# A change to a kernel

A Trainium2 kernel in raw Bass. Each change is traced through the code before it is run; then its result is given, and at the end why.

## The inputs

From the reference program:

~~~python
kernel_name = 'mk_vit_tower_cls_d1_tok_img1024_r4_669928'
~~~

The reference program's inputs, by name, type and shape:

~~~text
x: float32 [32, 256, 256, 1]
cls_tok: float32 [1, 1, 256]
L0_tok_Wa: float32 [1024, 1]
L0_tok_ba: float32 [1]
L0_tok_Wd1: float32 [3072, 3]
L0_tok_bd1: float32 [3]
L0_tok_Wd2: float32 [12288, 3]
L0_tok_bd2: float32 [3]
L0_tok_Wd3: float32 [49152, 3]
L0_tok_bd3: float32 [3]
L0_attn_R: float32 [256, 256]
L0_ffn_gate_w: float32 [8, 256]
L0_ffn_ln_gamma: float32 [256]
L0_ffn_ln_beta: float32 [256]
L0_ffn_fc1s: float32 [8, 1024, 256]
L0_ffn_b1s: float32 [8, 1024]
L0_ffn_fc2s: float32 [8, 256, 1024]
L0_ffn_b2s: float32 [8, 256]
~~~

## The kernel

This version passes the check below. Parts that the changes do not touch are left out, as marked.

~~~python
from contextlib import ExitStack
import concourse.bass as bass
from concourse import mybir
ALU = mybir.AluOpType
ACT = mybir.ActivationFunctionType
AX_X = mybir.AxisListType.X
F32 = mybir.dt.float32
F32R = mybir.dt.float32r
BF16 = mybir.dt.bfloat16
F16 = mybir.dt.float16
I32 = mybir.dt.int32
P = 128
NB = 32
# ... lines 14 to 16 left out
NT = 257
NE = 8
NF = 1024
KTOK = NB * NT // NE
# ... lines 21 to 30 left out
ROUNDS = 12
# ... lines 32 to 34 left out
for _name, _n in [("sign", 3), ("rep1", 2 * P), ("rep2", P), ("rep3", 2 * P), ("ident", P), ("same", P), ("before", P), ("causal", P),
                  ("slot", 9), ("batch", 1), ("diag", CG), ("pick", NJ), ("fold", P), ("mixed", 4 * CG), ("blocks", P),
                  ("owner", 5), ("levels", 5 * ROUNDS + 3)]:
# ... lines 38 to 41 left out
def build_program(nc, x, cls_tok, Wa, ba, Wd1, bd1, Wd2, bd2, Wd3, bd3, R, gate_w, gate_wT, gamma, beta,
                  fc1T, b1, fc2T, b2, b2T, const, out, debug=None):
    ctx = ExitStack()
    with ctx:
# ... lines 46 to 49 left out
        rows = nc.dram_tensor("rows", [NB * NT, DG], F32).ap()
        out_rows = out.rearrange("b t d -> (b t) d")
        bank = [ctx.enter_context(nc.psum_tensor(f"bank{i}", [P, 512], F32)) for i in range(8)]
# ... lines 53 to 68 left out
        bet = sb("bet", [P, 2])
# ... lines 70 to 78 left out
        V = sb("V", [P, 2, NT])
        ge = sb("ge", [P, 2, NT])
        eq = sb("eq", [P, 2, NT])
        sc = sb("sc", [P, 2, NT])
        one = sb("one", [P, NT])
# ... lines 84 to 96 left out
        mm2 = sb("mm2", [P, 2])
        cgt = sb("cgt", [P, 2])
        need = sb("need", [P, 2])
        tot = sb("tot", [P, 2])
        beg = sb("beg", [P, 2])
        fin = sb("fin", [P, 2])
        begM = sb("begM", [P, 5, 2])
        finM = sb("finM", [P, 5, 2])
        TB = sb("TB", [P, 2, NT + 3], BF16)
# ... lines 106 to 110 left out
        jk = sb("jk", [P, NT], BF16)
# ... lines 112 to 122 left out
        sgn = [bank[0][:, 0:NT], bank[6][:, 0:NT], bank[7][:, 0:NT], jk[:, :]]
        levelp = bank[5][:, 0:5 * ROUNDS + 3]
# ... lines 125 to 157 left out
        ET = [sb(f"ET{i}", [P, 2, NT]) for i in range(2)]
        GT = [sb(f"GT{i}", [P, 2, NE + NT]) for i in range(2)]
# ... lines 160 to 162 left out
        ST = [sb(f"ST{i}", [P, 16]) for i in range(2)]
# ... lines 164 to 183 left out
        junk = cyp
        cst8 = sb("cst8", [P, 24])
        cbn = sb("cbn", [P, 6])
        cpw = sb("cpw", [P, 4])
        cgl = sb("cgl", [P, NE])
        phase.close()
        WH = [[ctx.enter_context(nc.sbuf_tensor(f"w{l}{'hl'[i]}{eh}", [P, k, n], F32R)) for i in range(2)]
              for l, k, n in ((1, 2, NF), (2, 8, D)) for eh in range(2)]
        w1s, w2s = WH[0:2], WH[2:4]
        hT = [[ctx.enter_context(nc.sbuf_tensor(f"h{'hl'[i]}{p}", [P, 8, 384], F32R)) for i in range(2)]
              for p in range(2)]
        raw = ctx.enter_context(nc.sbuf_tensor("raw", [P, 2 * NF], F32))
        yT = [[ctx.enter_context(nc.sbuf_tensor(f"y{'hl'[i]}{p}", [P, 2, 384], F32R)) for i in range(2)]
              for p in range(2)]
        oT = ctx.enter_context(nc.sbuf_tensor("oT", [P, 2, TAIL_W], F32))
        ob = [ctx.enter_context(nc.sbuf_tensor(f"ob{i}", [P, D], F32)) for i in range(3)]
        yg = [ctx.enter_context(nc.sbuf_tensor(f"yg{i}", [P, 9, DG], F32)) for i in range(2)]
        names = """ld_first ld_const ld_x0 ld_x1 ld_x2 ld_x3 ld_par ld_band0 ld_band1 ld_band2 ld_band3 ld_bias ld_cls cvt wp wp_part wp_v rep lg_mm lg_m lg_r z_mm z_c z_e bw_t bw_c w8_mm w8 wide
# ... lines 202 to 208 stand in the diff
            if not isinstance(count, int) or count > 0:
                eng.wait_ge(s[name], count)
        def apart(eng):
            eng.nop(nofuse=True)
        LAG = 5
        UNROLL = 4
        W0, W1 = NE + 129, NE + NT
        KEYS = ((NE, W0), (W0 + NE, W0 + W1))
        class Step:
            def __init__(self, i, k):
                self.n, self.p, self.r = i * UNROLL + k, k % 2, k % 4
                self.h = i * (UNROLL // 2) + k // 2
                self.i, self.k = i, k
            def plus(self, d):
                return Step(self.i, self.k + d)
            def back(self, d):
                return Step(self.i, self.k - d)
        def spread_blocks(ops, m):
            blocks = OB[:, bass.ds(m.n, 1), :].rearrange("p b (g k) -> p (b g) k", k=CG)
# ... lines 228 to 244 left out
        class Job:
            def __init__(self, el, k):
                self.k, self.el, self.eh, self.c = k % 6, el + k // 6, k // 3 % 2, k % 3
                self.q, self.j, self.p = self.el * 2 + self.eh, el * 6 + k, k % 2
                self.e = self.q
                self.half, self.group = (self.q // 4, self.q % 4) if isinstance(self.q, int) else (1, self.q - 4)
                self.q_next = not (isinstance(self.q, int) and self.q == NE - 1)
                self.t0, self.t1 = CHUNKS[self.c]
                self.by_tokens = self.c < 2 or not self.q_next
                self.w = sum(SLOTS[self.t0:self.t1])
        def scaled_by_act(job):
            return isinstance(job.j, int) and job.j <= 4
        def place_bank(job, t):
            return bank[6 + t % 2] if isinstance(job.q, int) and job.q == 0 else bank[7]
        def at_job(job, j):
            return job and isinstance(job.j, int) and job.j == j
# ... lines 261 to 277 left out
        def jobs(eng, emit):
            def one(el, k):
# ... lines 280 to 285 left out
                emit(Job(el, k - 1) if k or not isinstance(el, int) or el else None, Job(el, k),
                     Job(el, k + 1) if not last or k < 5 else None,
                     [(Job(el, f), t) for f, t in tiles if not last])
# ... lines 289 to 295 left out
            emit(Job(3, 5), None, None, [])
        block = ctx.enter_context(nc.Block())
        @block.sync
        def _(sp):
# ... lines 300 to 321 left out
            sp.dma_start(bet[:, :], beta).then_inc(s["ld_par"], 16)
# ... lines 323 to 341 left out
            def weights(el, eh, layer):
# ... lines 343 to 348 left out
                if layer:
                    after(sp, "oadd", (q - 1) * 6)
# ... lines 351 to 355 left out
            sp.wait_ge(s["gt_v"], 2)
            for h in range(NH):
                sp.dma_start(vt[:, :, h, :], GL[:, :, h, :]).then_inc(s["vt_st"], 16)
# ... lines 359 to 368 left out
        def _(po):
# ... lines 370 to 376 left out
            def columns(m):
# ... lines 378 to 383 left out
                g.tensor_tensor(dst[:, :, 128:256].rearrange("p h (g c) -> p h g c", c=CG // 2), x0, x1, ALU.subtract)
                po.wait_ge(s["xc_l"], m.n + 1)
                g.tensor_tensor(dst[:, :, 0:64], L1[:, :, 0::2], L1[:, :, 1::2], ALU.add)
                g.tensor_tensor(dst[:, :, 64:128], L1[:, :, 0::2], L1[:, :, 1::2], ALU.subtract).then_inc(s["xc"], 1)
# ... lines 388 to 435 left out
            def low(eh, q, layer, half):
                hi, lo = (w1s, w2s)[layer][eh]
                po.wait_ge(s["whi"], (q * 2 + layer) * 2 + half + 1)
                rest = g.tensor_tensor(flat(lo, half), raw[:, half * NF:(half + 1) * NF], flat(hi, half), ALU.subtract)
                rest.then_inc(s[f"wlo{half}"], 1)
            po.wait_ge(s["gt_v"], 2)
            for layer in range(2):
                for half in range(2):
                    po.wait_ge(s[f"wld{half}"], (layer + 1) * 16)
                    g.tensor_copy(flat((w1s, w2s)[layer][0][0], half), raw[:, half * NF:(half + 1) * NF])\
                        .then_inc(s["whi"], 1)
                    low(0, 0, layer, half)
            tok = bass.IndirectOffsetOnAxis
            def gather(job, t):
                eh, m = job.eh, SLOTS[t]
                po.wait_ge(s["ixd"], job.q * 9 + t + 1)
# ... lines 452 to 455 left out
            def keep_index(job):
# ... lines 457 to 460 left out
                elif job.q == 1:
                    po.wait_ge(s["ixd"], 2 * 9)
                elif job.q == 1:
                    po.wait_ge(s["ixd"], 2 * 9)
                apart(po)
                g.tensor_copy(sidx[eh][:, 0:8], idx[eh][:, 0:8])
                g.tensor_copy(sidx[eh][0:SLOTS[8], 8:9], idx[eh][0:SLOTS[8], 8:9]).then_inc(s["idc"], 1)
            def scatter(job, t):
                m = SLOTS[t]
                po.wait_ge(s["omul"], job.q * 9 + t + 1)
                if t == 0:
                    po.wait_ge(s["idc"], job.q + 1)
# ... lines 473 to 482 left out
            po.wait_ge(s["vt_st"], 32)
            for t in range(9):
                gather(Job(0, 0), t)
            keep_index(Job(0, 0))
            def emit(prev, cur, nxt, _tiles):
                split = nxt and cur.q_next and cur.c != 1
                far = Job(cur.el, cur.k + 2) if cur and (cur.q_next or cur.c == 0) else None
# ... lines 490 to 495 left out
                for u in range(3):
                    if split and u < 2:
# ... lines 498 to 503 left out
                if cur and cur.c == 1 and cur.q_next:
                    keep_index(Job(cur.el, cur.k + 2))
            jobs(po, emit)
        @block.scalar
        def _(act):
# ... lines 509 to 513 left out
            A = nc.scalar
            for h in range(NH):
                for n, levels in enumerate(((1, 3), (2,))):
                    act.wait_ge(s["rep"], 2 * h + n + 1)
                    for lv in levels:
                        last = A.activation(bsum[h][lv], RB[h][lv][1], ACT.Copy)
                    last.then_inc(s["wp_v"], 1)
            def mix_exp(i):
                act.wait_ge(s["z_c"], 3 * i + 3)
                A.activation(z2[:, i, 1:NJ], z2[:, i, 1:NJ], ACT.Exp)
                A.activation(z2[:, i, 0:1], zz[:, i, 0:1], ACT.Exp, scale=-1.0).then_inc(s["z_e"], 1)
            mix_exp(0)
            def mix_table(i):
                act.wait_ge(s["w8_mm"], i + 1)
                A.activation(OB[:, i * HB:(i + 1) * HB, :].rearrange("p b k -> p (b k)"), ZP[:, :], ACT.Copy)\
                    .then_inc(s["w8"], 1)
            mix_table(0)
            def base_rows(m, h):
                if h == 0:
                    after(act, f"base_st{m.p}", m.h * 16)
                half = A.activation(Bs[m.p][:, h, :], H1[m.r][:, h, :], ACT.Identity,
                                    bias=N6[1 - m.p][:, 2 + h:3 + h], scale=O1[1 - m.p][:, h:h + 1])
                if h == 1:
                    half.then_inc(s["base"], 1)
            def emit(t, _nxt, _a, b, c, d, _e, m):
                if isinstance(t.n, int) and t.n == EARLY + 8:
                    act.wait_ge(s["gt_c"], 6)
                    A.activation(GM[:, 0:EARLY, :, :], GL[:, 0:EARLY, :, :], ACT.Tanh).then_inc(s["gt_t"], 1)
                if isinstance(t.n, int) and t.n == 2:
                    act.wait_ge(s["cls_d"], 3)
                    A.activation(cgl[:, :], cgl[:, :], ACT.Tanh).then_inc(s["cls_a"], 1)
# ... lines 545 to 547 left out
                if c:
                    after(act, "sm", c.n - 1)
                    act.wait_ge(s["et"], c.n + 1)
                    A.activation(ET[c.p][:, :, 1:NT], Tb[:, :].rearrange("p (c t) -> p c t", c=2), ACT.Copy)\
                        .then_inc(s["et_ev"], 1)
                if d:
# ... lines 554 to 557 left out
                    A.activation(Pr[d.p][:, 0:129], Sb[:, KEYS[0][0]:KEYS[0][1]], ACT.Exp, bias=nmx[d.p][:, 0:1],
                                 accum_out=rsm[d.p][:, 0:1])
                    A.activation(Pr[d.p][:, 129:386], Sb[:, KEYS[1][0]:KEYS[1][1]], ACT.Exp, bias=nmx[d.p][:, 1:2],
# ... lines 561 to 563 left out
                    A.activation(TEG[:, bass.ds(d.n, 1), :, :].rearrange("p b h e -> p (b h) e"), Ex[d.r][:, :, D:DG],
                                 ACT.Copy).then_inc(s["teg"], 1)
# ... lines 566 to 568 left out
                if d:
                    after(act, "av", d.n - 1)
                    act.wait_ge(s["pt"], d.n + 1)
                    A.activation(PTS[d.p][:, :], Pb[:, 0:384], ACT.Copy).then_inc(s["pt_ev"], 1)
                if old:
                    base_rows(old, 1)
                if c:
                    act.wait_ge(s["er"], c.n + 1)
                    A.activation(GT[c.p][:, :, NE + 1:], Rb[:, :].rearrange("p (c t) -> p c t", c=2), ACT.Copy)\
                        .then_inc(s["er_ev"], 1)
                if b:
                    after(act, "av", b.n - 3)
                    act.wait_ge(s["nrm"], t.n + 1)
                    for h in range(NH):
                        last = A.activation(Ex[b.r][:, h, 0:D], hc[b.r][:, h, :], ACT.Identity,
                                            bias=N6[t.p][:, h:h + 1], scale=ST[t.p][:, 8 + h:9 + h])
                    last.then_inc(s["hcE"], 1)
                if m:
                    after(act, f"yp_st{m.p}", m.h * 16)
                    act.wait_ge(s["nrm"], t.n + 1)
                    for h in range(NH):
                        last = A.activation(Yp[m.p][:, h, :], H1[m.r][:, h, :], ACT.Identity,
                                            bias=N6[t.p][:, 4 + h:5 + h], scale=ST[t.p][:, 12 + h:13 + h])
                    last.then_inc(s["yp"], 1)
                if isinstance(t.n, int) and t.n == 4:
                    mix_table(1)
            steps(act, emit)
            for h in range(NH):
                base_rows(Step(0, NB - 1), h)
            act.wait_ge(s["pt"], NB)
            act.wait_ge(s["pt_ev"], NB)
            A.activation(levelp, cst("levels"), ACT.Copy).then_inc(s["levels"], 1)
            def high(eh, q, layer, half):
                hi = (w1s, w2s)[layer][eh][0]
                act.wait_ge(s[f"wld{half}"], (q * 2 + layer + 1) * 16)
                A.activation(flat(hi, half), raw[:, half * NF:(half + 1) * NF], ACT.Copy).then_inc(s["whi"], 1)
# ... lines 605 to 611 stand in the diff
                    act.wait_ge(s["yr"], job.j * 2 + d + 1)
                    A.activation(yT[job.p][0][:, d, 0:job.w], bank[2 + d][:, 0:job.w], ACT.Copy).then_inc(s["yhi"], 1)
            act.wait_ge(s["gt_c"], 12)
            A.activation(GM[:, EARLY:NB, :, :], GL[:, EARLY:NB, :, :], ACT.Tanh).then_inc(s["gt_t"], 1)
            A.activation(gelu0[:, :], GM[:, 0, 0, 0:1], ACT.Gelu_apprx_tanh)
            act.wait_ge(s["v_set"], 1)
            for r in range(ROUNDS):
                for eh in range(2):
                    after(act, f"try{eh}", r)
                    for j, k in enumerate((1, 3)):
                        tried = T4[eh][r % 2] if r else cst("levels")
                        with nc.allow_low_precision(reason="sums of 257 signs are exact in 16 bits"):
# ... lines 624 to 629 stand in the diff
                act.wait_ge(s["hmm"], n)
                apart(act)
                A.activation(h[:, 0:cur.w], h[:, 0:cur.w], ACT.Gelu_apprx_tanh,
                             bias=b1s[:, bass.ds(cur.e, 1), f]).then_inc(s["hact"], 1)
                act.wait_ge(s["hact"], n)
                A.activation(hT[cur.p][0][:, f, 0:cur.w], h[:, 0:cur.w], ACT.Copy).then_inc(s["hhi"], 1)
            def weighed(prev, t):
                m = SLOTS[t]
                if prev.by_tokens:
                    act.wait_ge(s["oadd"], prev.q * 6 + t + 1)
                    src = ot[t % 2][0:m, :]
                else:
                    act.wait_ge(s["obk"], prev.q + 1)
                    src = back_bank(t)[0:m, :]
                after(act, f"scat{t % 3}", (prev.q * 3 + t // 3) * 16)
                apart(act)
                A.activation(ob[t % 3][0:m, :], src, ACT.Copy,
                             scale=yg[prev.eh][0:m, t, bass.ds(prev.e + D, 1)]).then_inc(s["omul"], 1)
            def emit(prev, cur, nxt, _tiles):
# ... lines 649 to 661 left out
            high_rows(Job(0, 0))
            jobs(act, emit)
        @block.tensor
        def _(pe):
# ... lines 666 to 739 left out
            def keys(c, e):
                for j in range(2):
                    last = T.matmul(Rb[:, e * D:(e + 1) * D], Rw[:, j, e * P:(e + 1) * P], ET[c.p][:, j, 1:NT],
# ... lines 743 to 812 left out
            pe.wait_ge(s["vsp_t"], 2)
            for h in range(NH):
                for eh in range(2):
                    q = 2 * h + eh
                    last = T.transpose(bank[0][:, q * P:(q + 1) * P],
                                       GV[:, h, eh, :, :].rearrange("p e b -> p (e b)"), ident)
            last.then_inc(s["vsp"], 1)
            for r in range(ROUNDS):
                for eh in range(2):
                    after(pe, f"pass{eh}", r - 1)
                    total = bank[1 + 2 * eh + r % 2]
                    T.matmul(total[:, 0:3], cst("same"), kcol[:, 0:3], start=True, stop=False)
                    pe.wait_ge(s[f"by_v{eh}"], r + 1)
                    T.matmul(total[:, 2:3], sameh[:, :], cnd[eh][:, 0:1], start=False, stop=False)
                    pe.wait_ge(s[f"by_a{eh}"], r + 1)
                    T.matmul(total[:, 0:2], samen[:, :], cna[eh][:, :], start=False, stop=True).then_inc(s[f"thr{eh}"], 1)
            for eh in range(2):
                pe.wait_ge(s[f"pass{eh}"], ROUNDS - 1)
                total = bank[1 + 2 * eh + ROUNDS % 2]
# ... lines 832 to 839 stand in the diff
                T.matmul(total[:, 1:2], cst("before"), tot[:, half:half + 1], start=True, stop=True).then_inc(s["tk_mm"], 1)
# ... lines 841 to 848 stand in the diff
                if t == 0:
                    pe.wait_ge(s["oh_first" if split else "ohd"], job.q + 1)
                if t == 3 and split:
                    pe.wait_ge(s["ohd"], 1)
                after(pe, "smc", n - 1 if isinstance(job.q, int) and job.q == 0 else n)
                T.matmul(place_bank(job, t)[0:m, 0:NT + 3], oh[:, t * P:t * P + m], TB[:, job.half, :], start=True,
                         stop=True).then_inc(s["smm"], 1)
            def turn(job):
                after(pe, "yt", job.j * 2)
                if at_job(job, 3):
                    pe.wait_ge(s["tk_read"], 2)
                if at_job(job, 4):
                    pe.wait_ge(s["tc"], 2)
                pe.wait_ge(s[f"gat{job.eh}{job.c}"], 48 * (job.el + 1))
                for d in range(2):
                    for t in range(job.t0, job.t1):
                        m, at = SLOTS[t], (t - job.t0) * P
                        last = T.transpose(bank[2 + d][:, at:at + m], yg[job.eh][0:m, t, d * P:(d + 1) * P],
                                           ident[0:m, 0:m])
                    last.then_inc(s["yt_t"], 1)
            def first(cur, f):
                after(pe, "hlo", cur.j * 8 + f - 2)
                if f == 2 and isinstance(cur.j, int) and cur.j == 0:
                    pe.wait_ge(s["smc"], 9)
                for n, (d, i, k) in enumerate((d, i, k) for d in range(2) for i, k in PARTS):
                    if f == 0 and n % 3 == 0:
                        pe.wait_ge(s["yt"], cur.j * 2 + d + 1)
                    last = T.matmul(Lb[ring(cur, f)][:, 0:cur.w], w1s[cur.eh][i][:, d, f * P:(f + 1) * P],
                                    yT[cur.p][k][:, d, 0:cur.w], start=(n == 0), stop=(n == 5))
                last.then_inc(s["hmm"], 1)
            def token_term(prev, u, n):
                t, (f, i, k) = prev.t0 + u, TERMS[n]
                at = u * P
                if n == 0:
                    after(pe, "oadd", prev.q * 6 + t - 1)
                    if t < 2:
                        after(pe, "omul", prev.q * 9)
                if u == 0 and n % 3 == 0:
                    pe.wait_ge(s["hlo"], prev.j * 8 + f + 1)
                mm = T.matmul(bank[4 + t % 2][:, 0:D], hT[prev.p][i][:, f, at:at + P], w2s[prev.eh][k][:, f, :],
                              start=(n == 0), stop=(n == 23))
                if n == 23:
                    mm.then_inc(s["om"], 1)
            def tail_term(prev, d, n):
                f, i, k = TERMS[n]
                if n == 0:
                    after(pe, "oadd", prev.q * 6 + 5 + d)
                if d == 0 and n % 3 == 0:
                    pe.wait_ge(s["hlo"], prev.j * 8 + f + 1)
                mm = T.matmul(bank[4 + d][:, 0:TAIL_W], w2s[prev.eh][i][:, f, d * P:(d + 1) * P],
                              hT[prev.p][k][:, f, 0:TAIL_W], start=(n == 0), stop=(n == 23))
                if n == 23:
                    mm.then_inc(s["omt"], 1)
            def tail_back(prev):
                pe.wait_ge(s["oev"], prev.q * 2 + 2)
                for d in range(2):
                    for t in range(prev.t0, prev.t1):
                        m, at = SLOTS[t], (t - prev.t0) * P
                        last = T.transpose(back_bank(t)[0:m, d * P:(d + 1) * P], oT[:, d, at:at + m], ident)
                last.then_inc(s["obk"], 1)
            def emit(prev, cur, nxt, tiles):
                if cur:
                    if cur.c == 0:
                        for half in range(2):
                            pe.wait_ge(s[f"wlo{half}"], cur.q * 2 + 1)
# ... lines 914 to 919 stand in the diff
                                pe.wait_ge(s[f"wlo{half}"], prev.q * 2 + 2)
                        for u, n in second(prev, f):
                            (token_term if prev.by_tokens else tail_term)(prev, u, n)
                        if not prev.by_tokens and f == BACK_AT:
                            tail_back(prev)
                    if nxt and f == TURN_AT:
                        turn(nxt)
                    for tile in spread(tiles, f, 8):
                        place(*tile)
                    if at_job(cur, 1) and f == 7:
                        pe.wait_ge(s["yt"], nxt.j * 2 + 2)
                        asked(1, bank[3])
                    if at_job(cur, 2) and f == 7:
# ... lines 933 to 939 stand in the diff
            jobs(pe, emit)
        @block.vector
        def _(dve):
            v = nc.vector
            dve.wait_ge(s["ld_first"], 16)
            parts = [0]
            def weights_as_image(lv, h):
                B, sign = RB[h][lv], cst("sign")[:, lv - 1:lv]
                bs = bsum[h][lv]
                v.scalar_tensor_tensor(out=bs, in0=B[2], scalar=sign, in1=bs, op0=ALU.mult, op1=ALU.add)\
                    .then_inc(s["wp_part"], 1)
                parts[0] += 1
                dve.wait_ge(s["wp_part"], parts[0])
                j0 = 1 + 3 * (3 - lv)
                dst = WP[:, h, :, j0:j0 + 3].rearrange("p (x s u) j -> p x s u j", x=D >> lv, s=2)
                for q, op in ((0, ALU.add), (1, ALU.subtract)):
                    for u in range(1 << (lv - 1)):
                        last = v.scalar_tensor_tensor(out=dst[:, :, q, u, :], in0=B[0].rearrange("p (x j) -> p x j", j=3),
                                                      scalar=sign, in1=bs.rearrange("p (x j) -> p x j", j=3),
# ... lines 959 to 973 left out
            v.memset(kcol[:, 0:2], 4.0 * NT - 8.0 * (KTOK - 0.5) / NB)
# ... lines 975 to 978 left out
            def link(ins):
                k[0] += 1
                ins.then_inc(s["cls_t2"], 1)
                dve.wait_ge(s["cls_t2"], k[0])
            s["cls_t2"] = sem("cls_chain")
            link(v.bn_stats(cbn[:, :], clsb[:, :]))
            link(v.bn_aggr(cst8[:, 0:2], cbn[:, :]))
# ... lines 986 to 988 left out
            link(v.tensor_scalar(CX[:, 0:D], clsb[:, :], cst8[:, 0:1], cst8[:, 3:4], ALU.subtract, ALU.mult))
            for e in range(NE):
                last = v.tensor_tensor_reduce(out=junk[:, :], in0=CX[:, 0:D], in1=gwb[:, e, :], scale=1.0, scalar=0.0,
                                              op0=ALU.mult, op1=ALU.add, accum_out=CX[:, D + e:D + e + 1])
                last = link(last)
            link(v.tensor_tensor(ch[:, 0:D], clsb[:, :], CX[:, 0:D], ALU.add))
            v.tensor_copy(junk[:, 0:1], CX[:, 0:1]).then_inc(s["cls_t"], 1)
            def cls_logits(e0, e1):
                for e in range(e0, e1):
                    link(v.tensor_tensor_reduce(out=junk[:, :], in0=ch[:, 0:D], in1=gwb[:, e, :], scale=1.0, scalar=0.0,
                                                op0=ALU.mult, op1=ALU.add, accum_out=ch[:, D + e:D + e + 1]))
            def cls_stats():
                link(v.bn_stats(cbn[:, :], ch[:, 0:D]))
                link(v.bn_aggr(cst8[:, 4:6], cbn[:, :]))
                v.tensor_scalar(cpw[:, 0:1], cst8[:, 5:6], EPS, None, ALU.add)
                v.tensor_scalar(cpw[:, 1:2], cst8[:, 5:6], 1.0 + EPS, EPS * EPS, ALU.mult, ALU.add).then_inc(s["cls_d"], 1)
            def cls_rows():
                dve.wait_ge(s["cls_p"], 2)
                link(v.tensor_scalar(cyp[:, :], ch[:, 0:D], cst8[:, 4:5], cpw[:, 2:3], ALU.subtract, ALU.mult))
                v.tensor_tensor(cbs[:, :], cyp[:, :], ch[:, 0:D], ALU.add)
                link(v.tensor_scalar(cgl[:, :], sg[:, :], cst8[:, 4:5], None, ALU.mult))
                link(v.tensor_tensor(cgl[:, :], ch[:, D:DG], cgl[:, :], ALU.subtract))
                link(v.tensor_scalar(cgl[:, :], cgl[:, :], cpw[:, 2:3], None, ALU.mult))
                v.tensor_scalar(cyp[:, :], ch[:, 0:D], cst8[:, 4:5], cpw[:, 3:4], ALU.subtract, ALU.mult)\
# ... lines 1013 to 1032 left out
            def mix_in(i):
# ... lines 1034 to 1038 left out
                v.tensor_tensor(three(z2[:, i, 1:NJ]), three(zz[:, i, 1:NJ]),
                                mx3[:, i, :].unsqueeze(2).to_broadcast([HB, 3, 3]), ALU.subtract).then_inc(s["z_c"], 1)
            def mix_out(i):
                dve.wait_ge(s["z_e"], i + 1)
                v.tensor_reduce(mx3[:, i, :], three(z2[:, i, 1:NJ]), AX_X, ALU.add)
                link(v.tensor_scalar(ba1[:, i:i + 1], z2[:, i, 0:1], 1.0, None, ALU.add))
                v.reciprocal(mx3[:, i, :], mx3[:, i, :])
                link(v.reciprocal(ba1[:, i:i + 1], ba1[:, i:i + 1]))
# ... lines 1047 to 1078 left out
            def gate_terms(b0, b1, n):
                im = slice(b0, b1)
                v.tensor_scalar(sd0[:, im, :], col(b0, b1, 1, 4, 2, 1), EPS, None, ALU.add)
                v.tensor_tensor(dm[:, im, :], col(b0, b1, 0, 4, 2, 1), col(b0, b1, 4, 8, 2), ALU.subtract)
                v.tensor_tensor(GL[:, im, :, :], TUG[:, im, :, :], wide(col(b0, b1, 14, 16), b0, b1), ALU.mult)\
                    .then_inc(s["gt_c"], 1)
                dve.wait_ge(s["gt_c"], n + 1)
                v.tensor_tensor(sd0[:, im, :], sd0[:, im, :], col(b0, b1, 8, 10, 1, 1), ALU.mult).then_inc(s["gt_c"], 1)
# ... lines 1087 to 1089 left out
                dve.wait_ge(s["gt_c"], n + 2)
                v.tensor_tensor(TEG[:, im, :, :], TEG[:, im, :, :], wide(sd0[:, im, :], b0, b1), ALU.mult)\
                    .then_inc(s["gt_c"], 1)
            def gate_sums(b0, b1, n):
                im = slice(b0, b1)
                dve.wait_ge(s["gt_c"], n + 3)
                v.tensor_tensor(GL[:, im, :, :], GL[:, im, :, :], TEG[:, im, :, :], ALU.add).then_inc(s["gt_c"], 1)
                dve.wait_ge(s["gt_c"], n + 4)
                v.tensor_tensor(GL[:, im, :, :], GL[:, im, :, :], GM[:, im, :, :], ALU.add).then_inc(s["gt_c"], 1)
            def gate_scaled(b0, b1, n):
                im = slice(b0, b1)
                dve.wait_ge(s["gt_c"], n + 5)
                v.tensor_tensor(GL[:, im, :, :], GL[:, im, :, :], wide(col(b0, b1, 10, 12), b0, b1), ALU.mult)\
                    .then_inc(s["gt_c"], 1)
            def gate_values(b0, b1, n):
                dve.wait_ge(s["gt_t"], n)
# ... lines 1106 to 1108 left out
                last.then_inc(s["vsp_t"], 1)
            def emit(t, _nxt, a, _b, c, d, _e, _m):
# ... lines 1111 to 1127 left out
                if a:
# ... lines 1129 to 1133 left out
                    v.tensor_tensor(I1[:, :, 1::2], I2[:, :, :], Z[:, :, 64:128], ALU.subtract).then_inc(s["inv"], 1)
                    dve.wait_ge(s["inv"], a.n + 1)
                    v.tensor_tensor(hc[a.r][:, :, 0::2], I1[:, :, :], Z[:, :, 128:256], ALU.add)
                    v.tensor_tensor(hc[a.r][:, :, 1::2], I1[:, :, :], Z[:, :, 128:256], ALU.subtract).then_inc(s["q"], 1)
# ... lines 1138 to 1208 left out
            for h in range(NH):
                v.tensor_scalar(GL[:, :, h, :], GM[:, :, h, :], 1.0, 0.5, ALU.add, ALU.mult).then_inc(s["gt_v"], 1)
            dve.wait_ge(s["vsp"], 1)
            last = v.tensor_copy(V[:, :, 1:NT].rearrange("p a (h t) -> p a h t", h=NH),
                                 bank[0][:, :].rearrange("p (h a t) -> p a h t", h=NH, a=2))
            last.then_inc(s["v_set"], 1)
            dve.wait_ge(s["v_set"], 1)
            def level(r):
                return levelp[:, 4 * r:4 * r + 4]
            def distance(r):
                return levelp[:, 4 * ROUNDS + r:4 * ROUNDS + r + 1]
            def tries(r, eh):
                return T4[eh][r % 2] if r else cst("levels")
            def count(r, eh):
# ... lines 1223 to 1225 left out
                if r < ROUNDS - 1:
                    v.tensor_scalar(N4[eh][:, :], level(r + 1), tries(r, eh)[:, 0:1], None, ALU.add)\
                        .then_inc(s[f"next{eh}"], 1)
            def thresholds_passed(r, eh, n):
                dve.wait_ge(s[f"thr{eh}"], r + 1)
                v.tensor_scalar(pas[:, 0:n], bank[1 + 2 * eh + r % 2][:, 0:n], 0.0, None, ALU.is_ge, ALU.add,
                                accum_out=passed[eh][:, :]).then_inc(s[f"pass{eh}"], 1)
                dve.wait_ge(s[f"pass{eh}"], r + 1)
# ... lines 1234 to 1239 left out
            def last_places(eh):
                thresholds_passed(ROUNDS - 1, eh, 3)
                v.scalar_tensor_tensor(out=Tl[:, eh:eh + 1], in0=distance(ROUNDS - 1), scalar=passed[eh][:, :],
                                       in1=tries(ROUNDS - 1, eh)[:, 0:1], op0=ALU.mult, op1=ALU.add)\
                    .then_inc(s[f"tlo{eh}"], 1)
                dve.wait_ge(s[f"tlo{eh}"], 1)
                v.tensor_scalar(T2[eh][:, :], levelp[:, 5 * ROUNDS:5 * ROUNDS + 2], Tl[:, eh:eh + 1], None, ALU.add)\
                    .then_inc(s[f"tlo{eh}"], 1)
                dve.wait_ge(s[f"tlo{eh}"], 2)
                for k in range(2):
                    last = v.tensor_scalar((ge, eq)[k][:, eh, :], V[:, eh, :], T2[eh][:, k:k + 1], None, ALU.is_ge, ALU.add,
                                           accum_out=cnd[eh][:, k:k + 1])
                last.then_inc(s[f"by_v{eh}"], 1)
            def found(eh):
                thresholds_passed(ROUNDS, eh, 2)
                v.scalar_tensor_tensor(out=Tf[:, eh:eh + 1], in0=levelp[:, 5 * ROUNDS + 2:5 * ROUNDS + 3],
                                       scalar=passed[eh][:, :], in1=Tl[:, eh:eh + 1], op0=ALU.mult, op1=ALU.add)\
                    .then_inc(s[f"tf{eh}"], 1)
            dve.wait_ge(s["levels"], 1)
            for eh in range(2):
                count(0, eh)
            for r in range(ROUNDS - 1):
                for eh in range(2):
                    decide(r, eh)
# ... lines 1264 to 1271 stand in the diff
                                accum_out=cgt[:, half:half + 1])
                v.tensor_scalar(eq[:, half, :], V[:, half, :], Tf[:, half:half + 1], None, ALU.is_equal, ALU.add,
                                accum_out=tot[:, half:half + 1]).then_inc(s["tk_c"], 1)
            def ranked_at(half):
                dve.wait_ge(s["tk_c"], 2 * half + 1)
                link(v.tensor_tensor_scan(sc[:, half, :], one[:, :], eq[:, half, :], 0.0, ALU.mult, ALU.add))
            def asked_for(half, total):
                h = slice(half, half + 1)
                dve.wait_ge(s["tk_mm"], 2 * half + 1)
                v.tensor_scalar(need[:, h], total[:, 0:1], -1.0, float(KTOK), ALU.mult, ALU.add)
                v.tensor_copy(mm2[:, h], total[:, 1:2]).then_inc(s["tk_read"], 1)
                dve.wait_ge(s["tk_read"], half + 1)
                link(v.tensor_tensor(need[:, h], need[:, h], mm2[:, h], ALU.subtract))
            def taken(half):
                h = slice(half, half + 1)
                link(v.scalar_tensor_tensor(out=eq[:, half, :], in0=sc[:, half, :], scalar=need[:, h],
                                            in1=eq[:, half, :], op0=ALU.is_le, op1=ALU.mult))
                link(v.tensor_tensor(ge[:, half, :], ge[:, half, :], eq[:, half, :], ALU.add))
            def ranked(half):
                link(v.tensor_tensor_scan(sc[:, half, :], one[:, :], ge[:, half, :], 0.0, ALU.mult, ALU.add))
                v.tensor_copy(tot[:, half:half + 1], sc[:, half, NT - 1:NT]).then_inc(s["tk_c"], 1)
            def slots(half):
                v.tensor_tensor(TB[:, half, 0:NT], sc[:, half, :], ge[:, half, :], ALU.subtract)
                v.tensor_copy(TB[:, half, NT:NT + 1], cst("batch"))
            def slots_of_images(half, total):
# ... lines 1297 to 1307 stand in the diff
                last.then_inc(s["tc"], 1)
# ... lines 1309 to 1314 stand in the diff
            slots(0)
            slots_of_images(0, bank[2])
            s["ohu"] = sem("slots_begun")
            s["row"] = sem("row_chain")
            def one_hot(job, c0=0, c1=KTOK, begun="ohu", done="ohd"):
                after(dve, "smm", job.q * 9)
                v.tensor_scalar(ohu[:, c0:c1], iot[:, c0:c1], begM[:, bass.ds(job.group, 1), job.half], None, ALU.is_ge)\
                    .then_inc(s[begun], 1)
                dve.wait_ge(s[begun], job.q + 1)
                v.scalar_tensor_tensor(out=oh[:, c0:c1], in0=iot[:, c0:c1], scalar=finM[:, bass.ds(job.group, 1), job.half],
                                       in1=ohu[:, c0:c1], op0=ALU.is_lt, op1=ALU.mult).then_inc(s[done], 1)
            def place(job, t):
                m, n = SLOTS[t], job.q * 9 + t
                if t == 0:
                    if not isinstance(job.q, int) or job.q > 1:
                        for c in range(3):
                            dve.wait_ge(s[f"gat{job.eh}{c}"], 48 * job.el)
                        dve.wait_ge(s["idc"], job.q - 1)
                B = place_bank(job, t)
                dve.wait_ge(s["smm"], n + 1)
                v.tensor_scalar(rk[0:m, t:t + 1], cst("slot")[0:m, t:t + 1], B[0:m, NT + 1:NT + 2], B[0:m, NT + 2:NT + 3],
                                ALU.subtract, ALU.subtract)
                v.tensor_scalar(rowf[0:m, t:t + 1], B[0:m, NT:NT + 1], float(NT), -1.0, ALU.mult, ALU.add)\
                    .then_inc(s["row"], 1)
                dve.wait_ge(s["row"], n + 1)
                v.tensor_scalar(jk[0:m, :], B[0:m, 0:NT], rk[0:m, t:t + 1], None, ALU.is_le, ALU.add,
                                accum_out=pos[0:m, t:t + 1]).then_inc(s["smc"], 1)
                dve.wait_ge(s["smc"], n + 1)
                v.tensor_scalar(idx[job.eh][0:m, t:t + 1], pos[0:m, t:t + 1], rowf[0:m, t:t + 1], None, ALU.add)\
# ... lines 1344 to 1351 stand in the diff
            def low_rows(job):
                for d in range(2):
                    dve.wait_ge(s["yhi"], job.j * 2 + d + 1)
                    v.tensor_tensor(yT[job.p][1][:, d, 0:job.w], bank[2 + d][:, 0:job.w],
                                    yT[job.p][0][:, d, 0:job.w], ALU.subtract).then_inc(s["yt"], 1)
            def low_hidden(cur, f):
                dve.wait_ge(s["hhi"], cur.j * 8 + f + 1)
                v.tensor_tensor(hT[cur.p][1][:, f, 0:cur.w], Lb[ring(cur, f)][:, 0:cur.w],
                                hT[cur.p][0][:, f, 0:cur.w], ALU.subtract).then_inc(s["hlo"], 1)
            def with_bias(prev, t):
                m = SLOTS[t]
                if t == 0:
                    dve.wait_ge(s[f"bld{prev.eh}"], (prev.el + 1) * 16)
                dve.wait_ge(s["om"], prev.q * 6 + t + 1)
                if t < 2:
                    after(dve, "omul", prev.q * 9)
                else:
                    dve.wait_ge(s["omul"], prev.q * 9 + t - 1)
                v.tensor_tensor(ot[t % 2][0:m, :], bank[4 + t % 2][0:m, 0:D], b2b[prev.eh][0:m, :], ALU.add)\
                    .then_inc(s["oadd"], 1)
            def tail_bias(prev, d):
                dve.wait_ge(s["omt"], prev.q * 2 + d + 1)
                if d == 0:
                    after(dve, "obk", prev.q)
                apart(dve)
                v.tensor_scalar(oT[:, d, :], bank[4 + d][:, 0:TAIL_W], b2c[:, bass.ds(prev.e, 1), d], None,
                                ALU.add).then_inc(s["oev"], 1)
            def emit(prev, cur, nxt, tiles):
                for f in SLICES:
# ... lines 1381 to 1388 left out
                    if nxt and f == TURN_AT and not scaled_by_act(nxt):
                        scaled(nxt)
                    if nxt and f == LOW_AT:
                        low_rows(nxt)
                    if at_job(cur, 1) and f == 0:
                        above(1)
                    if at_job(cur, 1) and f == 3:
                        ranked_at(1)
                    if at_job(cur, 2) and f == 0:
                        asked_for(1, bank[3])
                    if at_job(cur, 2) and f == 2:
                        taken(1)
                    if at_job(cur, 2) and f == 5:
                        ranked(1)
                    if at_job(cur, 2) and f == 7:
                        slots(1)
                    if at_job(cur, 3) and f == 0:
                        slots_of_images(1, bank[3])
                    for tile in spread(tiles, f, 8):
                        place(*tile)
            dve.wait_ge(s["ld_par"], 112)
            dve.wait_ge(s["zero"], 2)
            one_hot(Job(0, 0), 0, 3 * P, "oh_begun", "oh_first")
            for t in range(3):
                place(Job(0, 0), t)
# ... lines 1414 to 1420 stand in the diff
    import numpy as np
    c = np.zeros((P, NCONST), np.float32)
    def put(name, a):
        c[:a.shape[0], CONST[name][0]:CONST[name][1]] = a
    put("ident", np.eye(P))
    haar, scale = np.zeros((P, P)), np.zeros(P)
    level = np.zeros(P, int)
    at = 0
    for lv, low in ((3, True), (3, False), (2, False), (1, False)):
        n = 1 << lv
        for y in range(P >> lv):
            haar[at, y * n:(y + 1) * n] = 1
            if not low:
                haar[at, y * n + n // 2:(y + 1) * n] = -1
            scale[at] = 1.0 / n
            level[at] = 0 if low else {3: 1, 2: 2, 1: 3}[lv]
            at += 1
    q = np.arange(P)
    own, img = q // NB, q % NB
    same = own[:, None] == own[None, :]
    put("same", same)
    put("before", same & (img[:, None] < img[None, :]))
# ... lines 1443 to 1445 left out
    put("batch", img[:, None])
# ... lines 1447 to 1450 left out
    first = {1: 1, 2: 4, 3: 7}
    mixed = np.zeros((NJ, CG, LEAF, CG))
    for g in range(LEAF):
        for p in range(P):
# ... lines 1455 to 1457 left out
            elif r == g:
                j = first[r] + 2
            elif r > g:
                j = first[r]
            else:
                j = first[g] + 1
            row = haar[p, 0:CG]
            mixed[j, :, g, :] += (1 / 8, 1 / 8, 1 / 4, 1 / 2)[g] * scale[p] * np.outer(row, row)
# ... lines 1466 to 1469 left out
    levels = [k * 0.25 ** (r + 1) for r in range(ROUNDS) for k in range(4)] + [0.25 ** (r + 1) for r in range(ROUNDS)]
    put("levels", np.tile(np.array(levels + [0.5 ** 25, 0.5 ** 24, 0.5 ** 25]), (P, 1)))
# ... lines 1472 to 1476 left out
def kernel(x, cls_tok, L0_tok_Wa, L0_tok_ba, L0_tok_Wd1, L0_tok_bd1, L0_tok_Wd2, L0_tok_bd2, L0_tok_Wd3, L0_tok_bd3,
# ... lines 1478 to 1506 left out
    out = nc.dram_tensor("out_0", (NB, NT, D), F32, kind="ExternalOutput").ap()
# ... lines 1508 to 1510 left out
~~~

## The check

Each version is built for the chip and then run in the instruction-level simulator with its race detector on. The run must end, and the outputs must be finite and agree with the reference within bounds. A version can fail by a data race, a semaphore race, a deadlock, NaN or inf, wrong values, a read of memory that it has not written, or a refusal by the build. The simulator fills memory that was never written with NaN and refuses most reads of bytes that still belong to an earlier tile.

## Change 1, to the kernel above

~~~diff
--- before.py
+++ after.py
@@ -202,7 +202,7 @@
             cls_d cls_p cls_a cls_t et0 et_cls g_cls g_copy cls_st cls_g zero
             xc xc_l z_done i4 inv q st0_b st0 var pow nrm st_set hcE et et_ev er er_ev eg_ev sm nmax pexp pt pt_ev av u h1 rv
             st1_b st1 tug teg base yp tab base_st0 base_st1 yp_st0 yp_st1
-            gt_c gt_t gt_v vt_st vsp_t vsp levels v_set thr0 thr1 tc by_v0 by_v1 by_a0 by_a1 pass0 pass1 next0 next1 try0 try1 tlo0 tlo1 tf0 tf1 tk_c tk_read tk_mm oh_begun oh_first
+            gt_c gt_t gt_v vt_st vsp_t vsp levels v_set thr0 thr1 tc by_v0 by_v1 by_a0 by_a1 pass0 pass1 next0 next1 try0 try1 tlo0 tlo1 tf0 tf1 tk_c tk_read tk_mm img beg_out oh_begun oh_first
             ohd smm smc ixc ixd wld0 wld1 bld0 bld1 whi wlo0 wlo1 hhi hlo yhi yr gat00 gat01 gat02 gat10 gat11 gat12 yt_t yt hmm hact om oadd omul omt oev obk scat0 scat1 scat2 idc""".split()
         s = {n: sem(n) for n in names}
         def after(eng, name, count):
@@ -605,7 +605,7 @@
             def high_rows(job):
                 after(act, "hmm", (job.j - 1) * 8)
                 for d in range(2):
-                    if scaled_by_act(job):
+                    if scaled_by_act(job) and not (d and at_job(job, 0)):
                         act.wait_ge(s["yt_t"], job.j * 2 + d + 1)
                         A.activation(bank[2 + d][:, 0:job.w], bank[2 + d][:, 0:job.w], ACT.Identity, scale=gam[:, d:d + 1],
                                      bias=bet[:, d:d + 1]).then_inc(s["yr"], 1)
@@ -624,6 +624,11 @@
                             last = A.activation(sgn[2 * eh + j], V[:, eh, :], ACT.Sign, bias=tried[:, k:k + 1], scale=-1.0,
                                                 accum_out=cna[eh][:, j:j + 1])
                     last.then_inc(s[f"by_a{eh}"], 1)
+            act.wait_ge(s["beg_out"], 1)
+            A.activation(TB[:, 0, NT + 1:NT + 2], beg[:, 0:1], ACT.Copy).then_inc(s["img"], 1)
+            act.wait_ge(s["img"], 1)
+            A.activation(TB[:, 0, NT + 2:NT + 3], TB[:, 0, NT + 1:NT + 2], ACT.Identity, bias=beg[:, 0:1], scale=-1.0)\
+                .then_inc(s["img"], 1)
             def hidden(cur, f):
                 n = cur.j * 8 + f + 1
                 h = Lb[ring(cur, f)]
@@ -832,8 +837,6 @@
                 T.matmul(total[:, 0:2], cst("same"), kcol[:, 2:4], start=True, stop=False)
                 pe.wait_ge(s[f"by_v{eh}"], ROUNDS + 1)
                 T.matmul(total[:, 0:2], sameh[:, :], cnd[eh][:, :], start=False, stop=True).then_inc(s[f"thr{eh}"], 1)
-            for eh in range(2):
-                pe.wait_ge(s[f"pass{eh}"], ROUNDS + 1)
             def asked(half, total):
                 pe.wait_ge(s["tk_c"], 2 * half + 1)
                 T.matmul(total[:, 0:1], cst("same"), cgt[:, half:half + 1], start=True, stop=True)
@@ -841,8 +844,10 @@
             def begun(half, total):
                 pe.wait_ge(s["tk_c"], 2 * half + 2)
                 T.matmul(total[:, 2:3], cst("before"), tot[:, half:half + 1], start=True, stop=True).then_inc(s["tk_mm"], 1)
+            pe.wait_ge(s["pass0"], ROUNDS + 1)
             asked(0, bank[2])
             begun(0, bank[2])
+            pe.wait_ge(s["pass1"], ROUNDS + 1)
             def place(job, t):
                 n, m = job.q * 9 + t, SLOTS[t]
                 split = isinstance(job.q, int) and job.q == 0
@@ -914,6 +919,8 @@
                 for f in SLICES:
                     if cur:
                         first(cur, f)
+                    if at_job(cur, 0) and f == 0:
+                        place(Job(0, 0), 8)
                     if prev:
                         if prev.c == 0 and f == 0:
                             for half in range(2):
@@ -933,7 +940,8 @@
                         pe.wait_ge(s["yt"], nxt.j * 2 + 2)
                         begun(1, bank[3])
             pe.wait_ge(s["tc"], 1)
-            for t in range(9):
+            pe.wait_ge(s["img"], 2)
+            for t in range(8):
                 place(Job(0, 0), t)
                 if t == 5:
                     turn(Job(0, 0))
@@ -1264,8 +1272,7 @@
                     count(r + 1, eh)
             for eh in range(2):
                 last_places(eh)
-            for eh in range(2):
-                found(eh)
+            found(0)
             def above(half):
                 dve.wait_ge(s[f"tf{half}"], 1)
                 v.tensor_scalar(ge[:, half, :], V[:, half, :], Tf[:, half:half + 1], None, ALU.is_gt, ALU.add,
@@ -1297,11 +1304,13 @@
                 h, n = slice(half, half + 1), slice(NT + 1, NT + 2)
                 dve.wait_ge(s["tk_c"], 2 * half + 2)
                 dve.wait_ge(s["tk_mm"], 2 * half + 2)
-                v.tensor_tensor(fin[:, h], total[:, 2:3], tot[:, h], ALU.add)
-                v.tensor_copy(beg[:, h], total[:, 2:3])
-                link(v.tensor_copy(TB[:, half, n], total[:, 2:3]))
-                link(v.tensor_copy(mm2[:, h], TB[:, half, n]))
-                v.tensor_tensor(TB[:, half, NT + 2:NT + 3], beg[:, h], mm2[:, h], ALU.subtract)
+                v.tensor_copy(beg[:, h], total[:, 2:3]).then_inc(s["beg_out"], 1)
+                link(v.tensor_tensor(fin[:, h], total[:, 2:3], tot[:, h], ALU.add))
+                dve.wait_ge(s["beg_out"], half + 1)
+                if half:
+                    link(v.tensor_copy(TB[:, half, n], total[:, 2:3]))
+                    link(v.tensor_copy(mm2[:, h], TB[:, half, n]))
+                    v.tensor_tensor(TB[:, half, NT + 2:NT + 3], beg[:, h], mm2[:, h], ALU.subtract)
                 for e in range(2):
                     last = v.tensor_tensor((begM, finM)[e][:, :, half], (beg, fin)[e][:, h].to_broadcast([P, 5]),
                                            cst("owner"), ALU.mult)
@@ -1309,6 +1318,7 @@
                 dve.wait_ge(s["tc"], half + 1)
             above(0)
             ranked_at(0)
+            found(1)
             asked_for(0, bank[2])
             taken(0)
             ranked(0)
@@ -1344,8 +1354,8 @@
                     .then_inc(s["ixd"], 1)
                 if t == 8 and job.q_next:
                     one_hot(Job(job.el, job.eh * 3 + 3))
-            def scaled(job):
-                for d in range(2):
+            def scaled(job, first=0):
+                for d in range(first, 2):
                     dve.wait_ge(s["yt_t"], job.j * 2 + d + 1)
                     v.tensor_scalar(bank[2 + d][:, 0:job.w], bank[2 + d][:, 0:job.w], gam[:, d:d + 1],
                                     bet[:, d:d + 1], ALU.mult, ALU.add).then_inc(s["yr"], 1)
@@ -1414,7 +1424,8 @@
             one_hot(Job(0, 0), 3 * P, KTOK, "ohu", "ohd")
             for t in range(3, 9):
                 place(Job(0, 0), t)
-                if t == 6:
+                if t == 5:
+                    scaled(Job(0, 0), 1)
                     low_rows(Job(0, 0))
             jobs(dve, emit)
 def constants():
~~~

### Trace

1. The hunks in order.
- Names: semaphores `img` and `beg_out` are added.
- `high_rows` (ACT): for job 0, the d=1 scaling of bank[3] is skipped.
- ACT after the rounds: two activations write `TB[:, 0, NT+1]` and `TB[:, 0, NT+2]` from `beg`, incrementing `img`.
- PE: the joint wait on `pass0`/`pass1` is split around `asked(0)`/`begun(0)` on bank[2].
- PE `emit`: `place(Job(0, 0), 8)` moves after `first(cur, 0)`; the prologue waits `img` 2 and runs t=0..7.
- DVE: `found(1)` moves after `ranked_at(0)`.
- DVE `slots_of_images`: `beg` is written first with `beg_out`, `fin` gets a link, and the TB columns are written only for half 1.
- DVE `scaled` gains `first`; the prologue calls `scaled(Job(0,0),1)` and `low_rows` at t=5 instead of `low_rows` at t=6.

2. New names: both sit in the `names` string, and `s = {n: sem(n) for n in names}` creates them. `img` is incremented only by ACT; `beg_out` only by DVE. Closed.

3. Does ACT read `beg` before it is written? DVE runs `v.tensor_copy(beg[:, h], total[:, 2:3]).then_inc(s["beg_out"], 1)`, and ACT waits `beg_out` 1. The first activation rounds `beg` to bf16 in column NT+1; ACT waits `img` 1; the second computes `-TB + beg`, the residual that the removed subtraction gave. Values agree.

4. Does PE read those columns late enough? It waits `tc` 1 and `img` 2 before `place(Job(0,0),0)`. `slots(0)` writes only columns 0..NT, before a link and `tc`. Half 1 still writes its own columns on DVE. No two writers share bytes.

5. `begM`/`finM` read `beg` and `fin`. `fin` is linked, and `dve.wait_ge(s["beg_out"], half + 1)` gives 1 for half 0 and 2 for half 1, matching one increment per call. Closed.

6. Does the split pass wait free a bank too soon? At ROUNDS=12 the totals are in bank[1] (eh 0) and bank[3] (eh 1). `asked(0)` writes bank[2], last used by eh 0 at r=11; `pass0` 13 comes after DVE has read it. Bank[3] is next written by `turn(Job(0,0))`, after `pe.wait_ge(s["pass1"], ROUNDS + 1)`. `found(1)` reads bank[3] before that increment. No conflict arises.

7. Can `found(1)` deadlock? It waits `thr1` 13, issued by PE ahead of `asked(0)`, and needing `by_v1` 13 from `last_places(1)`, earlier on DVE. PE reaches `place` only after `pass1` 13, which DVE gives without any `place`. `above(1)` waits `tf1`, which `found(1)` sets. No cycle.

8. Moved tile 8. PE prologue: places 0..5, `turn`, places 6 and 7. Then `first(cur, 0)` waits `yt` 1 and 2. DVE calls `low_rows` after place 5, so `yt` 2 does not need tile 8. PE then issues place 8, which waits `smc` 7; DVE's places 6 and 7 supply it, and DVE place 8 waits `smm` 9. At f=2 PE waits `smc` 9, issued after place 8. It uses bank[6]; the f=2 wait was already the guard on tile 8's bank use, and f=0, 1 ran without it. Tiles of q=1 come later on both engines, so the `smm` count keeps its order. No hang.

9. Does the new DVE scaling read ready data? `scaled(Job(0,0),1)` takes d=1 only: `dve.wait_ge(s["yt_t"], 2)`. PE raises `yt_t` to 1 after the bank[2] transposes and to 2 after the bank[3] ones. `turn` waits `gat00` 48, that is tiles 0..2, whose indices DVE has already made. `gam` and `bet` are covered by `ld_par` 112. Operands are fp32 PSUM with per-partition SBUF scalars, legal on VectorE. ACT is in bank[2] meanwhile, so no bank collision comes from these two scalings.

10. Who increments `yr`, and which wait counts it? ACT for job 0, d=0: waits `yt_t` 1, scales bank[2] in place with `.then_inc(s["yr"], 1)`, then `act.wait_ge(s["yr"], job.j * 2 + d + 1)`, which is `yr` 1, then copies bank[2] into `yT[0][0][:, 0, :]`. For d=1: no scaling; it waits `yr` 2 and copies bank[3]. DVE adds its own `yr` increment after `yt_t` 2. So values 1 and 2 come from two engines.

11. Is DVE's increment ordered after ACT's? Before it DVE has waited `smm` 6, its own `row`/`smc`, and `yt_t` 2. None comes from ACT's scaling of bank[2]: PE's `turn` goes from d=0 to d=1 with no wait on `yr` or `yhi`. ACT's first scaling depends only on `yt_t` 1 and ACT's position in its queue. Nothing orders the two.

12. By hand: `yt_t` reaches 1 and ACT starts 384 columns; three transposes later `yt_t` is 2 and DVE starts 384 columns. If DVE finishes first, `yr` is 1 and ACT's wait is met by bank[3]'s scaling while its own bank[2] write may still be in flight. The Trainium skill's cost table puts a PSUM instruction of this size at a few hundred nanoseconds on either engine, so the finish order is not fixed by any large margin. ACT could also start late.

13. Does ACT's FIFO close it? The kernel places explicit waits between dependent instructions on one engine, and the Trainium skill's Vector page reports that a ScalarE accumulator output used as the next op's `scale` is read stale without a semaphore. The `yr` 1 wait is therefore the only completion proof for bank[2], and either increment can now meet it. For d=1 the wait for 2 needs both and is sound. From job 1 (`yr` 3, 4) to job 4 ACT alone increments. A later hand-over to DVE follows whole jobs, separated by the `yt` chain, so this overlap is new.

14. Weighing: the `img`/`beg_out` path, the bank[3] hand-over and the moved tile 8 close. `yr` does not: two unordered increments from ACT and DVE can both satisfy ACT's wait for 1. The ambiguity is in the dependency structure on every schedule, even if the order happens to be benign; a stale bank[2] read would be its consequence. The forecast is a report on semaphore `yr` at job 0.

Verdict before the run: it fails with a semaphore race (chance of passing: 9 in 100).

### Result

The version failed with a semaphore race.

~~~text
SemaphoreRace: DVE (I-9141) increments semaphore 225:yr from 1 to 2 and is not ordered after Activation (I-2291)'s wait for it >= 1, which can be met by Activation (I-2289) (incremented it to 1) and also by this update: on hardware the wait may pass after either.
~~~

## Trying a fix

Steps 10 to 12 found it: DVE's I-9141, the bank[3] scaling, raises `yr` (225) to 2 unordered against Activation's I-2289 and its wait at I-2291. DVE's increment must follow ACT's; a wait for `yr` 1 before `scaled(Job(0, 0), 1)` supplies that and keeps the hand-over.

~~~diff
--- before.py
+++ after.py
@@ -1426,4 +1426,5 @@
                 place(Job(0, 0), t)
                 if t == 5:
+                    dve.wait_ge(s["yr"], 1)
                     scaled(Job(0, 0), 1)
                     low_rows(Job(0, 0))
~~~

With the wait, only ACT's first scaling can supply count 1, and DVE's increment follows it; ACT's next increment follows its own wait for 2. The added wait needs only `yt_t` 1 and ACT's arrival at `high_rows(Job(0, 0))`, neither of which needs a later DVE instruction, so no deadlock is expected. The remaining risk is a second fault around the moved tile 8, partly in left-out lines, that the first report hid. Chance of passing: 86 in 100.

The patched version passed the check.

The run confirms that the check passes with the one added wait; each hunk was not tested alone, and the patched version was not run on a chip. The fault is cured, with more order than needed: DVE's bank[3] scaling can no longer overlap ACT's bank[2] scaling. While both engines raise `yr`, DVE's increment does have to follow ACT's, since ACT's wait for 1 is to be met by ACT's increment alone. A semaphore of its own for DVE, with ACT's second wait and the later `yr` counts changed to match, would not need that order.

## Why change 1 failed

For a wait for at least a count, an increment that it does not count is safe if ordered after the wait, or after the increments that it does count. Before the change ACT alone raised `yr` for job 0, with its wait for 1 between its two scalings, so the second increment came after that wait. Moving the second scaling to DVE removed that order.

On a chip, a DVE increment arriving first would let ACT's copy of bank[2] start without proof that its scaling landed. The semaphore would be wrong as a guard. Whether the copy reads stale depends on ACT's same-engine behaviour: the Trainium skill's PSUM page calls the queue strict FIFO, and its measured stale ScalarE read concerns an accumulator output used as `scale`. Actual harm is not settled and not run.

The trace in hindsight. The trace's forecast was right, and steps 10 and 11 decided it.

Step 13's "only completion proof for bank[2]" is a statement about semaphores; whether ACT's queue alone would order the copy is not settled.

Step 8 is false in "DVE's places 6 and 7 supply it": `smc` rises by one per tile, so place 6 brings it to 7 without place 7. Its conclusion, no hang, stands.

Step 12's finish order is an estimate. The patched version keeps the `img`, `beg_out`, `found(1)` and tile 8 edits unchanged, and its pass agrees with the conclusions of steps 3 to 8 in the simulator.

To carry over. When one of several increments of a counting semaphore moves to another engine, check each wait for at least a count below the final total again: where each increment adds 1, as here, every increment that it does not count must be ordered after the wait, or after the increments that it counts.
